# A change to a kernel

A Trainium2 kernel in raw Bass. Each change is traced through the code before it is run; then its result is given, and at the end why.

## The inputs

From the reference program:

~~~python
kernel_name = 'mk_flamingo_gated_d1_seqx_r8_b3f39c'
~~~

The reference program's inputs, by name, type and shape:

~~~text
x: float32 [16, 128, 256]
ctx_2048: float32 [16, 128, 256]
g_xattn: float32 [1]
g_ffn: float32 [1]
L0_xattn_ssm_kernel: float32 [16, 256]
L0_xattn_D: float32 [16]
L0_ffn_w_router: float32 [256, 32]
L0_ffn_corr_bias: float32 [32]
L0_ffn_gate_w: float32 [32, 256, 176]
L0_ffn_up_w: float32 [32, 256, 176]
L0_ffn_down_w: float32 [32, 176, 256]
L0_ffn_sh_gate_w: float32 [256, 352]
L0_ffn_sh_up_w: float32 [256, 352]
L0_ffn_sh_down_w: float32 [352, 256]
~~~

## The kernel

This version passes the check below. Parts that the changes do not touch are left out, as marked.

~~~python
import numpy as np
import concourse.bass as bass
from concourse import mybir
from contextlib import ExitStack
P = 128
B, HD, L = 16, 128, 256
NH, DH = 16, 8
BLK = L // P
GB = 4
NG = B // GB
HALF = NH // 2
NP = DH * (DH + 1) // 2
# ... lines 13 to 17 left out
M = 176
MH = M // 2
SHM = 2 * M
SHP = -(-SHM // P)
SHP_AT = [min(c * P, SHM - P) for c in range(SHP)]
T = B * HD
KC = L // P
# ... lines 25 to 33 left out
WGU_E = KC * 2 * M
# ... lines 35 to 37 left out
CTX_AT = EARLY * WGU_E
TOE_AT = CTX_AT + NG * BLK * HD * GB
XN_AT = TOE_AT + NH * L
PROD_AT = XN_AT + GB * L
PROD_H = BLK * HALF * NP * GB
CONV_AT = PROD_AT + 2 * PROD_H
CONV_H = HALF * BLK * NP * GB
PARTS = 4
assert BLK * GB * 2 * P <= CONV_H
Z_AT = CONV_AT + 2 * CONV_H
Z_SIZE = CELLS * DH * DH
TMP_AT = Z_AT + Z_SIZE
TMP_SIZE = 2432
WIDE_AT = TMP_AT + TMP_SIZE - 3 * P
WIDE_A_AT = WIDE_AT - 2 * P
# ... lines 53 to 61 stand in the diff
WD_MID = (TMP_AT - WD_AT) // WD_E // 2 * 2
WD_LAST = (X2T_AT - WD_AT) // WD_E // 2 * 2
assert WD_AT <= CONV_AT
WORK = 2048
NX = 4
NPICK = 24
YR = 16
XT_AT = 0
SG_AT = XT_AT + 2 * L
H_AT = SG_AT + 2 * M
HT_AT = H_AT + 2 * M
MASK_AT = HT_AT + 2 * L
TW_AT = MASK_AT + 2 * E
TE_AT = TW_AT + NPICK
assert TE_AT + NTILES <= WORK and NX <= GB
S = 3
# ... lines 78 to 83 left out
KNOWN = (NG - 1) * GB
# ... lines 85 to 90 left out
IN_RANGE = "the tile table is made on the chip with every value clamped to its range"
def build(nc, x, ctx_t, toeplitz, g_xattn, g_ffn, skip_d, w_router, corr_bias,
# ... lines 93 to 100 left out
    with ctx:
        def sb(name, shape, dt=fp32):
            return ctx.enter_context(nc.sbuf_tensor(name, shape, dt))
        def sem(name):
            return ctx.enter_context(nc.semaphore(name))
        arena_at = -(-nc.sbuf_base // 32) * 32
        arena = sb("arena", [P, ARENA])
# ... lines 108 to 111 left out
        shgu_sb = sb("shgu_sb", [P, KC, 2 * SHM])
        shd_sb = sb("shd_sb", [P, SHP, L])
# ... lines 114 to 118 left out
        ident = sb("ident", [P, P])
        bias_sb = sb("bias_sb", [P, E])
        skip_sb = sb("skip_sb", [P, NH])
        gates = sb("gates", [P, 2])
        before_b = sb("before_b", [P, P], bf16)
        ones_b = sb("ones_b", [P, P], bf16)
        mask_b = sb("mask_b", [P, NG, GB, E], bf16)
# ... lines 126 to 142 left out
        bank = [ctx.enter_context(nc.psum_tensor(f"bank{i}", [P, 512], fp32)) for i in range(8)]
        def win(t, at, dims, parts=P):
            return bass.AP(t, at, [[int(np.prod(t.shape[1:])), parts]] + [list(d) for d in dims])
        pay = [payload[:, :, :], payload_2[:, :, :]]
        router_sb = win(arena, ROUTER_AT, [[E, KC], [1, E]])
# ... lines 148 to 154 left out
        consts_done = sem("consts_done")
        iota_done = sem("iota_done")
        toe_done = sem("toe_done")
        tanh_done = sem("tanh_done")
        blank_done = sem("blank_done")
        blanks_stored = sem("blanks_stored")
        table_steps = sem("table_steps")
        norm_others_done = sem("norm_others_done")
        vstep = sem("vector_steps")
        norm_x_done, norm_done, xn_ready, qT_ready, q_ready = sem("norm_x_done"), sem("norm_done"), sem("xn_ready"), sem("qT_ready"), sem("q_ready")
        products_ready, conv_ready, conv_copied = sem("products_ready"), sem("conv_ready"), sem("conv_copied")
        pairs_summed, attn_ready = sem("pairs_summed"), sem("attn_ready")
        x2_ready, x2T_ready, x2T_copied = sem("x2_ready"), sem("x2T_ready"), sem("x2T_copied")
        logits_ready, scores_ready = sem("logits_ready"), sem("scores_ready")
        mask_ready, rank_ready, slots_ready = sem("mask_ready"), sem("rank_ready"), sem("slots_ready")
# ... lines 170 to 176 stand in the diff
        counts_ready, meta_ready, meta_spread, tables_ready = (
            sem("counts_ready"), sem("meta_ready"), sem("meta_spread"), sem("tables_ready"))
        meta_a_ready, meta_a_spread, tables_a_ready = sem("meta_a_ready"), sem("meta_a_spread"), sem("tables_a_ready")
        last_blank_stored = sem("last_blank_stored")
        early_in, last_in = sem("early_weights_in"), sem("last_weights_in")
        late_in = [sem(f"late_weights_in{i}") for i in range(2)]
        t_loaded = [sem(f"tile_loaded{i}") for i in range(NX)]
        t_xT, t_x, t_gu, t_silu, t_h = sem("t_xT"), sem("t_x"), sem("t_gu"), sem("t_silu"), sem("t_h")
        t_hT, t_hT_copied, t_y, t_y_copied = sem("t_hT"), sem("t_hT_copied"), sem("t_y"), sem("t_y_copied")
        t_masked, t_picked = sem("t_masked"), sem("t_picked")
        all_added = sem("all_added")
        t_added = [sem(f"tile_added{i}") for i in range(NX)]
        sums_in = [[sem(f"sum{i}_in{c}") for c in range(len(CHUNKS))] for i in range(S)]
        f_added, f_done = sem("final_added"), sem("final_done")
        out_stored = sem("out_stored")
# ... lines 192 to 199 left out
        def table_value(eng, table, at, high):
            return nc.values_load_multi_w_load_instructions(
                table[0:1, bass.ds(at, 1)], engines=[eng.engine], min_val=0, max_val=high,
# ... lines 203 to 206 left out
                return
            with eng.If(last <= n):
                ending(n)
            with eng.Else():
                next_block(n + 1)
                more_blocks(eng, last, n + 1, ending, next_block)
        tile_e = win(work, TE_AT, [[1, NTILES]])
        xT_half = lambda t, k: win(work, XT_AT + t % 2 * L + k * P, [[1, P]])
        hT_half = lambda t, c: win(work, HT_AT + t % 2 * L + c * P, [[1, P]], parts=MH)
        y_at = [(blank, 0)]
        y_at += [(b, i * L) for b, n in ((q_sb, 4), (shgu_sb, 5), (shd_sb, SHP), (shout, GB - 1)) for i in range(n)]
        y_row = lambda t: win(*y_at[t % YR], [[1, L]])
        pick_w = lambda t: win(work, TW_AT + t % NPICK, [[1, 1]])
        def shout_at(b):
# ... lines 221 to 226 stand in the diff
        def pairs(s, d):
            return win(arena, PROD_AT + s * PROD_H + PAIR_AT[d],
                       [[HALF * GB * NP, BLK], [NP, HALF * GB], [1, DH - d]])
        def load_up(eng, a, b, done):
            eng.dma_start(wgu[:, a * WGU_E:b * WGU_E].rearrange("p (e n) -> p e n", n=2 * WGU_E),
                          w_gu[a // 2:b // 2].rearrange("e p n -> p e n")).then_inc(done, 16)
        def load_down(eng, a, b, done):
            eng.dma_start(wd[:, a * WD_E:b * WD_E].rearrange("p (e n) -> p e n", n=2 * WD_E),
                          w_down[a // 2:b // 2].rearrange("e p n -> p e n")).then_inc(done, 16)
        GATES_IN, REST_IN = 16 * 2, 16 * 6
        def load_toe(eng, s):
            eng.dma_start(win(arena, TOE_AT + s * HALF * L, [[1, HALF * L]]),
                          toeplitz[:, s * HALF * L:(s + 1) * HALF * L]).then_inc(toe_in[s], 16)
        V_FIRST, V_LOOP = 28, 31
        @block.sync
        def _(sp):
# ... lines 243 to 247 left out
            sp.dma_start(win(arena, CTX_AT + CG, [[CG, NG - 1], [1, CG]]),
                         ctx_t[1:NG].rearrange("g p n -> p g n")).then_inc(rest_in, 16)
            sp.dma_start(bias_sb[:, :], corr_bias.partition_broadcast(P)).then_inc(rest_in, 16)
            sp.dma_start(router_sb[:, :, :], w_router.rearrange("(c p) e -> p c e", p=P)).then_inc(rest_in, 16)
            sp.dma_start(shgu_sb[:, :, 0:SHM], sh_gu[0].rearrange("(c p) m -> p c m", p=P)).then_inc(rest_in, 16)
            sp.dma_start(shgu_sb[:, :, SHM:2 * SHM], sh_gu[1].rearrange("(c p) m -> p c m", p=P)).then_inc(rest_in, 16)
            sp.dma_start(shd_sb[:, 0:SHP, :], sh_down.rearrange("(c p) n -> p c n", p=P)).then_inc(rest_in, 16)
# ... lines 255 to 264 left out
            def store_shared(g):
                for b in range(GB):
                    sp.wait_ge(sh_copied, g * GB + b + 1)
                    sp.dma_start(sums[0:T, :].rearrange("(p n) c -> p n c", n=B)[:, bass.ds(g * GB + b, 1), :],
                                 win(*shout_at(b), [[L, 1], [1, L]])).then_inc(sh_stored[b], 16)
            for g in range(NG - 2):
# ... lines 271 to 275 left out
            sp.wait_ge(conv_ready, NG * NH)
            for i, e in enumerate(range(EARLY, E, 2)):
                piece(i, load_up, e, e + 2)
            sp.wait_ge(attn_ready, 2 * NG)
            for i, e in enumerate(range(0, WD_MID, DOWN_PIECE)):
                piece(UP_PIECES + i, load_down, e, min(e + DOWN_PIECE, WD_MID))
            store_shared(NG - 2)
# ... lines 283 to 294 left out
            sp.wait_ge(payload_free, NG)
# ... lines 296 to 300 left out
            sp.wait_ge(payload_free, NG + 1)
# ... lines 302 to 313 left out
        def _(pool):
# ... lines 315 to 320 left out
            nc.gpsimd.memset(ident[:, :], 0.0)
            nc.gpsimd.memset(before_b[:, :], 0.0)
            link(nc.gpsimd.memset(ones_b[:, :], 1.0))
            nc.gpsimd.affine_select(out=ident[:, :], in_=ident[:, :], compare_op=ALU.not_equal, fill=1.0,
# ... lines 325 to 332 left out
            nc.gpsimd.tensor_scalar(list_b[:, :], iota_e[:, :], float(LIST // P), None, ALU.mult)
            link(nc.gpsimd.tensor_scalar(tile_at[:, :], iota_e[:, 0:T // P], float(P), None, ALU.mult))
            link(nc.gpsimd.tensor_scalar(tok_id[:, :], win(lane_dump, 0, [[0, B]]), float(B), None, ALU.mult))
            for p in pay:
                nc.gpsimd.memset(p[:, :, SCORE_END:ROW], 0.0)
            link(nc.gpsimd.tensor_tensor(tok_id[:, :], tok_id[:, :], iota_e[:, 0:B], ALU.add))
            nc.gpsimd.memset(blank[:, :], 0.0).then_inc(consts_done, 1)
            pool.wait_ge(consts_done, 1)
            nc.gpsimd.tensor_copy(blank[:, TOK_AT:TOK_AT + 1], dump[:, :]).then_inc(blank_done, 1)
            pool.wait_ge(blanks_stored, 48)
            pool.sem_inc(payload_free, 1)
            for g in range(NG):
                pool.wait_ge(slots_ready, g + 1)
                pool.sem_inc(held, 1)
                for b in range(GB):
                    for k in range(TOPK):
                        sent = (g * GB + b) * TOPK + k
                        if sent >= AHEAD:
# ... lines 351 to 357 stand in the diff
                            lists, bass.IndirectOffsetOnAxis(ap=slots[:, g % 2, b, k:k + 1], axis=0),
                            pay[g % 2][:, b, :], None).then_inc(scattered[sent % AHEAD], 16)
                for landed in scattered:
                    pool.wait_ge(landed, (g + 1) * (GB * TOPK // AHEAD * 16))
                pool.sem_inc(payload_free, 1)
            def add_tile(t):
                pool.wait_ge(t_y_copied, t + 1)
                pool.wait_ge(t_picked, t + 1)
                if t >= S:
                    pool.wait_ge(t_added[(t - S) % NX], nth(t - S))
                pool.sem_inc(held, 1)
                nc.gpsimd.indirect_dma_start(
                    sums, bass.IndirectOffsetOnAxis(ap=dest[:, t % NPICK:t % NPICK + 1], axis=0),
                    y_row(t), None, compute_op=ALU.add).then_inc(t_added[t % NX], 16)
# ... lines 372 to 380 left out
            for stored in sh_stored:
                pool.wait_ge(stored, 16 * (NG - 1))
# ... lines 383 to 389 left out
        def _(act):
            act.dma_start(skip_sb[:, :], skip_d.partition_broadcast(P)).then_inc(skip_in, 16)
            act.dma_start(gates[:, 0:1], g_xattn.partition_broadcast(P)).then_inc(gates_in, 16)
            act.dma_start(gates[:, 1:2], g_ffn.partition_broadcast(P)).then_inc(gates_in, 16)
            load_toe(act, 0)
            act.wait_ge(rows_in, 16)
            load_toe(act, 1)
            act.wait_ge(iota_done, 6)
            act.wait_ge(skip_in, 16)
            def scale_identity(s):
                for h in range(s * HALF, (s + 1) * HALF):
                    last = nc.scalar.activation(win(work, h * P, [[1, P]]), ident[:, :], ACT.Identity,
                                                scale=skip_sb[:, h:h + 1])
                last.then_inc(skip_done, 1)
            scale_identity(0)
            def group(g, attend, route):
                def empty_conv(heads):
                    for h in heads:
# ... lines 408 to 424 stand in the diff
                    else:
                        act.wait_ge(norm_x_done, 1)
                    for b in range(GB):
                        scale, bias = (norm_x[:, i, bass.ds((g + 1) * GB + b, 1)] for i in range(2))
                        last = nc.scalar.activation(win(arena, XN_AT + b * L, [[1, L]]), rows[:, bass.ds((g + 1) * GB + b, 1), :],
                                                    ACT.Identity, bias=bias, scale=scale)
                        if b % 2:
                            last.then_inc(xn_ready, 1)
                    if not route:
                        scale_identity(1)
                    for p in range(2):
                        act.wait_ge(qT_ready, (g + 1) * 2 + p + 1)
                        for b in range(2):
                            last = nc.scalar.copy(
                                win(q_sb, (2 * p + b) * DH, [[DH * GB, BLK], [BLK * DH * GB, NH], [1, DH]]),
# ... lines 440 to 447 stand in the diff
                    copy_shared(g - 1, GB - 1)
                if route:
                    act.wait_ge(norm_done, g + 1)
                    act.wait_ge(payload_free, max(1, g))
                    act.sem_inc(held, 1)
                    for b in range(GB):
                        last = nc.scalar.activation(pay[g % 2][:, b, 0:L], rows[:, bass.ds(g * GB + b, 1), :],
                                                    ACT.Identity, bias=norm[:, 1, b:b + 1], scale=norm[:, 0, b:b + 1])
                        if b % 2:
                            last.then_inc(x2_ready, 1)
                    for p in range(2):
                        act.wait_ge(x2T_ready, g * 2 + p + 1)
                        nc.scalar.copy(win(arena, X2T_AT + p * 512, [[1, 512]]), bank[p][:, :]).then_inc(x2T_copied, 1)
                    if attend:
                        empty_conv(range(HALF + 2, HALF + 4))
                    nc.scalar.activation(spare[:, :], lane[:, :], ACT.Sigmoid)
                    act.wait_ge(logits_ready, g + 1)
                    nc.scalar.activation(pay[g % 2][:, :, SCORE_AT:SCORE_END], win(bank[4], 0, [[E, GB], [1, E]]),
                                         ACT.Sigmoid).then_inc(scores_ready, 1)
                    silu(0)
# ... lines 468 to 479 stand in the diff
            nc.scalar.activation(gates[:, :], gates[:, :], ACT.Tanh).then_inc(tanh_done, 1)
            for g in range(NG - 1):
                group(g, True, True)
            group(NG - 1, False, True)
            act.wait_ge(tables_ready, 1)
            for stored in sh_stored:
                act.wait_ge(stored, 16 * (NG - 1))
            load_down(act, WD_MID, WD_LAST, last_in)
            act.wait_ge(sh_added, GB)
            load_down(act, WD_LAST, E, last_in)
            def silu(t):
                act.wait_ge(t_gu, t + 1)
                if t >= 2:
                    act.wait_ge(t_h, t - 1)
                nc.scalar.activation(win(work, SG_AT + t % 2 * M, [[1, M]]), bank[2 + t % 2][:, 0:M],
                                     ACT.Silu).then_inc(t_silu, 1)
            def copy_hT(t):
# ... lines 497 to 499 left out
                nc.scalar.copy(win(work, HT_AT + t % 2 * L, [[1, L]], parts=MH),
# ... lines 501 to 508 left out
            def tile_step(t):
                silu(t)
# ... lines 511 to 531 left out
        def _(dve):
            count = [0]
            def group(g, attend, route, start):
# ... lines 535 to 541 left out
                def layernorms(row, n, r, done):
# ... lines 543 to 550 left out
                    link(nc.vector.tensor_scalar(y.bitcast(i32), v.bitcast(i32), -0.5, float(0x5F3759DF),
                                                 ALU.mult, ALU.add))
                    for i in range(3):
                        link(nc.vector.tensor_tensor(z, y, y, ALU.mult))
                        link(nc.vector.scalar_tensor_tensor(z, z, -0.5, v, ALU.mult, ALU.mult))
                        link(nc.vector.scalar_tensor_tensor(r[:, 0, :] if i == 2 else y, z, 1.5, y, ALU.add, ALU.mult))
                    nc.vector.scalar_tensor_tensor(r[:, 1, :], moments[:, 0:n, 0], -1.0, r[:, 0, :],
                                                   ALU.mult, ALU.mult).then_inc(done, 1)
                def products():
                    for s in range(2):
                        for d in range(DH):
                            last = nc.vector.tensor_tensor(pairs(s, d), context(g + 1, s, 0, DH - d),
                                                           context(g + 1, s, d, DH - d), ALU.mult)
                        last.then_inc(products_ready, 1)
                        if not route:
# ... lines 566 to 570 left out
                def times_q(s, between=None):
# ... lines 572 to 575 left out
                    for d in range(DH):
                        y = win(arena, CONV_AT + s * CONV_H + PAIR_AT[d], [[NP, CELLS], [1, DH - d]])
                        if d == 3 and between:
                            between()
                        ways = ((0, d * DH + d), (d, (DH - d) % DH * DH)) if d else ((0, 0),)
                        for i0, z0 in ways:
                            last = nc.vector.tensor_tensor(
                                win(arena, Z_AT + z0, [[DH * DH, CELLS], [1, DH - d]]), y,
                                win(q_sb, q_at + i0, [[DH, CELLS], [1, DH - d]]), ALU.mult)
                    link(last)
                cell = DH * DH
                def sum_to_parts(s, pair):
                    low, high = (win(arena, Z_AT + o + pair * 2 * DH,
                                     [[BLK * GB * cell, HALF], [cell, BLK * GB], [DH, 2], [1, DH]])
                                 for o in (0, PARTS * DH))
                    return nc.vector.tensor_tensor(
                        win(*part_at(2 * pair, s * HALF * DH), [[DH, HALF], [2 * P, BLK * GB], [P, 2], [1, DH]]),
                        low, high, ALU.add)
# ... lines 594 to 609 stand in the diff
                    nc.vector.tensor_copy(pay[g % 2][:, :, TOK_AT], tok_id[:, bass.ds(g * GB, GB)])
                    at = [TMP_AT]
                    def tmp(*shape):
                        n = int(np.prod(shape))
                        o = at[0]
                        at[0] += n
                        return o
                    def flat(o, n, step=1):
                        return win(arena, o, [[step, n]])
                    scores = pay[g % 2][:, :, SCORE_AT:SCORE_END]
                    sfc = tmp(GB, E)
                    link(nc.vector.tensor_tensor(win(arena, sfc, [[E, GB], [1, E]]), scores,
                                                 win(bias_sb, 0, [[0, GB], [1, E]]), ALU.add))
                    NP2 = GB * E // 2
                    hi2, lo2 = tmp(NP2), tmp(NP2)
# ... lines 625 to 646 left out
                    link(nc.vector.tensor_scalar(flat(flag, G4), flat(marked, G4), MARKED, MARK, ALU.is_ge, ALU.mult))
# ... lines 648 to 653 left out
                    return tmp, at
                def place_rows(tmp, at):
# ... lines 656 to 658 left out
                    if g == NG - 2:
                        nc.vector.tensor_copy(count_a[:, :], bank[4][:, 2 * GB * E:(2 * GB + 1) * E])
                    link(nc.vector.scalar_tensor_tensor(win(arena, place, [[E, GB], [1, E]]),
                                                        win(bank[4], GB * E, [[E, GB], [1, E]]), 1.0,
                                                        mask_b[:, g, :, :], ALU.add, ALU.mult))
# ... lines 664 to 666 left out
                    assert at[0] <= KNOWN_AT
                    nc.vector.tensor_scalar(slots[:, g % 2, :, 0:TOPK], win(arena, slot_f, [[8, GB], [1, TOPK]]), -1.0,
                                            None, ALU.add).then_inc(slots_ready, 1)
                if not route:
                    layernorms(0, GB, norm_x[:, :, 0:GB], norm_x_done)
                    dve.wait_ge(ctx_in, 16)
                if attend:
                    products()
                if route:
                    for p in range(2):
                        dve.wait_ge(attn_ready, g * 2 + p + 1)
                        r = rows[:, bass.ds(g * GB + 2 * p, 2), :].rearrange("p b l -> p (b l)")
                        last = nc.vector.scalar_tensor_tensor(r, bank[p][:, :], gates[:, 0:1], r, ALU.mult, ALU.add)
                    link(last, hold=True)
                    layernorms(g * GB, GB, norm, norm_done)
                    if not attend:
                        describe_known(link)
                else:
                    dve.wait_ge(others_in, 16)
                    dve.wait_ge(norm_x_done, 1)
                    layernorms(GB, B - GB, norm_x[:, :, GB:B], norm_others_done)
                if attend:
                    times_q(0)
                    if not route:
                        dve.wait_ge(toe_done, 2)
                    sum_to_parts(0, 0)
                    if not route:
                        sum_rest(0)
                if route:
                    chosen = choose()
                    shared_times(0)
                    if attend:
                        sum_rest(0)
# ... lines 700 to 717 stand in the diff
                    if route:
# ... lines 719 to 726 stand in the diff
                def tmp(n):
                    at[0] += n
                    return at[0] - n
                def flat(o, n=1):
                    return win(arena, o, [[1, n]])
                PAD, FULL = E // 2, KNOWN * HD // P
                cmp = tmp(EA * FULL)
                run = [tmp(PAD + E), tmp(PAD + E)]
                upto = tmp(1 + E)
                past, pn, ex, first, off, high, meta = tmp(E), tmp(E), tmp(1), tmp(1), tmp(1), tmp(1), tmp(2)
                assert at[0] <= WIDE_A_AT
                nc.vector.memset(flat(run[0], PAD + E), 0.0)
                nc.vector.memset(flat(run[1], PAD), 0.0)
                nc.vector.memset(flat(upto), 0.0)
# ... lines 741 to 752 left out
                link(nc.vector.tensor_tensor(flat(pn, E), flat(past, E), taken_a[:, :], ALU.mult))
# ... lines 754 to 757 left out
                nc.vector.tensor_scalar(flat(high), flat(ex), -float(LIST), float(E * LIST), ALU.mult, ALU.add)
                link(nc.vector.tensor_scalar(flat(off), lane[:, :], flat(first), float(P), ALU.subtract, ALU.mult))
                link(nc.vector.tensor_tensor(flat(off), flat(off), flat(high), ALU.min))
                link(nc.vector.scalar_tensor_tensor(flat(meta), flat(ex), float(LIST), flat(off), ALU.mult, ALU.add))
# ... lines 762 to 769 left out
            def describe_tiles(between):
# ... lines 771 to 775 left out
                at = [TMP_AT]
                def tmp(n):
                    at[0] += n
                    return at[0] - n
# ... lines 780 to 788 left out
                chain(nc.vector.tensor_tensor(win(arena, cmp, [[T // P, E], [1, T // P]]), win(arena, cnt, [[1, E], [0, T // P]]),
                                              win(tile_at, 0, [[0, E], [1, T // P]]), ALU.is_gt))
                chain(nc.vector.tensor_reduce(flat(nt, E), win(arena, cmp, [[T // P, E], [1, T // P]]), AX, ALU.add))
                chain(nc.vector.tensor_tensor(flat(nt, E), flat(nt, E), taken_a[:, :], ALU.subtract))
                chain(nc.vector.tensor_copy(flat(run[0] + PAD, E), flat(nt, E)))
                s, src = 1, 0
                while s < E:
                    chain(nc.vector.tensor_tensor(flat(run[1 - src] + PAD, E), flat(run[src] + PAD, E),
                                                  flat(run[src] + PAD - s, E), ALU.add))
                    s, src = 2 * s, 1 - src
                nc.vector.tensor_scalar(tile_code[:, NTILES:NTILES + 1], flat(run[src] + PAD + E - 1), -float(BEYOND), None,
                                        ALU.add)
                past, pn, full, ex, first, n_e, last_e, skip, a_e = (
                    tmp(E), tmp(E), tmp(E), tmp(1), tmp(1), tmp(1), tmp(1), tmp(E), tmp(1))
# ... lines 803 to 809 stand in the diff
                chain(nc.vector.tensor_reduce(flat(last_e), flat(past, E), AX, ALU.max))
                chain(nc.vector.tensor_scalar(flat(past, E), iota_e[:, :], flat(ex), None, ALU.is_equal))
                nc.vector.tensor_tensor(flat(skip, E), flat(past, E), taken_a[:, :], ALU.mult)
                chain(nc.vector.tensor_tensor(flat(pn, E), flat(past, E), flat(cnt, E), ALU.mult))
# ... lines 814 to 819 stand in the diff
                chain(nc.vector.tensor_tensor(flat(start), flat(off), flat(top), ALU.min))
                chain(nc.vector.scalar_tensor_tensor(flat(meta), flat(ex), float(LIST), flat(start), ALU.mult, ALU.add))
                chain(nc.vector.tensor_tensor(flat(meta + 1), flat(ex), flat(last_e), ALU.min))
                chain(nc.vector.tensor_tensor(flat(meta + 2), flat(off), flat(start), ALU.subtract))
                assert at[0] <= WIDE_AT
                nc.vector.tensor_copy(win(arena, WIDE_AT, [[P, 3], [1, P]]), win(arena, meta, [[1, 3], [0, P]])).then_inc(meta_ready, 1)
            def spread_tables():
                dve.wait_ge(meta_spread, 1)
                nc.vector.tensor_copy(tile_row[:, NA:NTILES], bank[1][:, 0:P])
                nc.vector.tensor_copy(tile_code[:, NA:NTILES], bank[1][:, P:2 * P])
                nc.vector.tensor_copy(tile_e[:, NA:NTILES], bank[1][:, P:2 * P])
                nc.vector.tensor_scalar(tile_dump[:, NA:NTILES], bank[1][:, 2 * P:3 * P], lane[:, 0:1], dump[:, 0:1],
                                        ALU.is_gt, ALU.mult).then_inc(tables_ready, 1)
            dve.wait_ge(rows_in, 16)
# ... lines 834 to 838 left out
            for g in range(NG - 1):
                steps = group(g, True, True, g * V_LOOP + V_FIRST)
                assert steps == V_LOOP, steps
            group(NG - 1, False, True, V_FIRST + (NG - 1) * V_LOOP)
            dve.wait_ge(tables_ready, 1)
            dve.wait_ge(sh_added, GB)
# ... lines 845 to 849 left out
            def pick(t):
                dve.wait_ge(t_loaded[t % NX], nth(t))
                mask = win(work, MASK_AT + t % 2 * E, [[1, E]])
                nc.vector.scalar_tensor_tensor(mask, iota_e[:, :], tile_e[:, t:t + 1], payload[:, t % NX, SCORE_AT:SCORE_END],
                                               ALU.is_equal, ALU.mult).then_inc(t_masked, 1)
# ... lines 855 to 860 left out
            def times(t):
# ... lines 862 to 864 left out
                nc.vector.tensor_tensor(win(work, H_AT + t % 2 * M, [[1, M]]), win(work, SG_AT + t % 2 * M, [[1, M]]),
                                        bank[2 + t % 2][:, M:2 * M], ALU.mult).then_inc(t_h, 1)
# ... lines 867 to 878 left out
            for i in range(S - 1):
                for c, (lo, hi) in enumerate(CHUNKS):
# ... lines 881 to 884 left out
                    nc.vector.scalar_tensor_tensor(r, win(arena, (i * B + lo) * L, [[1, (hi - lo) * L]]), gates[:, 1:2], r,
                                                   ALU.mult, ALU.add).then_inc(f_added, 1)
            for c, (lo, hi) in enumerate(CHUNKS):
# ... lines 888 to 890 left out
                nc.vector.scalar_tensor_tensor(end, end, gates[:, 1:2], rows[:, lo:hi, :].rearrange("p b l -> p (b l)"),
                                               ALU.mult, ALU.add).then_inc(f_done, 1)
        @block.tensor
        def _(pe):
# ... lines 895 to 897 left out
            x2T = lambda b, k: win(arena, X2T_AT + (b * KC + k) * P, [[1, P]])
            CB = NP * GB
            def group(g, attend, route):
                def convolve(s, heads):
                    pe.wait_ge(products_ready, (g + 1) * 2 + s + 1)
                    if not route:
# ... lines 904 to 912 left out
                def attention():
                    pe.wait_ge(pairs_summed, g * 2 + 2)
                    for p in range(2):
                        for b in range(2):
                            for k in range(BLK):
                                for r in range(PARTS):
                                    tensor, at = part_at(r, (k * GB + 2 * p + b) * 2 * P)
                                    last = nc.tensor.matmul(bank[p][:, (b * BLK + k) * P:(b * BLK + k + 1) * P],
                                                            win(tensor, at, [[1, P]]), ident[:, :], is_transpose=True,
                                                            start=(r == 0), stop=(r == PARTS - 1))
                        last.then_inc(attn_ready, 1)
                def transpose_rows(source, made, count, to, ready):
                    for p in range(2):
                        pe.wait_ge(made, count(p))
                        for b in range(2):
                            for k in range(KC):
# ... lines 929 to 971 stand in the diff
                    shared_down(g - 1, GB - 1)
                if attend and route:
                    convolve(1, range(2, 3))
                if route:
                    transpose_rows(lambda b, k: pay[g % 2][:, b, k * P:(k + 1) * P],
                                   x2_ready, lambda p: g * 2 + p + 1, 0, x2T_ready)
                    if attend:
                        convolve(1, range(3, 4))
                    pe.wait_ge(x2T_copied, g * 2 + 2)
                    for b in range(GB):
                        for k in range(KC):
                            last = nc.tensor.matmul(bank[4][:, b * E:(b + 1) * E], x2T(b, k), router_sb[:, k, :],
                                                    start=(k == 0), stop=(k == KC - 1))
                    last.then_inc(logits_ready, 1)
                    if attend:
                        pe.wait_ge(q_ready, (g + 1) * 2 + 2)
                    else:
                        pe.wait_ge(meta_a_ready, 1)
                        for c in range(2):
                            last = nc.tensor.matmul(bank[1][:, c * NA:(c + 1) * NA], win(arena, WIDE_A_AT + c * P, [[1, P]]),
                                                    ident[:, 0:NA], start=True, stop=True)
                        last.then_inc(meta_a_spread, 1)
                    shared_up(0)
                if attend and route:
                    convolve(1, range(HALF // 2, HALF))
# ... lines 997 to 1004 stand in the diff
                    for seen in range(g * GB):
                        nc.tensor.matmul(rank(0), ones_b[:, :], each_b(mask_b, seen * E, GB), start=False, stop=False)
                    pe.wait_ge(mask_ready, g + 1)
                    for b in range(GB - 1):
                        nc.tensor.matmul(rank(b + 1), ones_b[:, :], each_b(mask_b, (g * GB + b) * E, GB - 1 - b),
                                         start=False, stop=False)
                    last = nc.tensor.matmul(rank(0), before_b[:, :], win(mask_b, g * GB * E, [[1, GB * E]]),
                                            start=False, stop=True)
                    if g == NG - 2:
                        for seen in range(KNOWN):
                            last = nc.tensor.matmul(bank[4][:, 2 * GB * E:(2 * GB + 1) * E], ones_b[:, :],
                                                    win(mask_b, seen * E, [[1, E]]), start=(seen == 0),
                                                    stop=(seen == KNOWN - 1))
                    last.then_inc(rank_ready, 1)
                    if not attend:
                        for seen in range(B):
# ... lines 1021 to 1043 stand in the diff
            for g in range(NG - 1):
                group(g, True, True)
            group(NG - 1, False, True)
            pe.wait_ge(tables_ready, 1)
            def xT(t):
                pe.wait_ge(t_loaded[t % NX], nth(t))
                if t >= 2:
                    pe.wait_ge(t_x, t - 1)
                for k in range(KC):
                    last = nc.tensor.transpose(bank[t % 2][:, k * P:(k + 1) * P],
                                               payload[:, t % NX, k * P:(k + 1) * P], ident[:, :])
                last.then_inc(t_xT, 1)
            def gate_up(t, e):
                if t == NA:
                    pe.wait_ge(last_in, 32)
# ... lines 1059 to 1061 left out
                for k in range(KC):
                    last = nc.tensor.matmul(bank[2 + t % 2][:, 0:2 * M], xT_half(t, k),
                                            wgu[:, bass.ds(e * WGU_E + k * 2 * M, 2 * M)],
                                            start=(k == 0), stop=(k == KC - 1))
                last.then_inc(t_gu, 1)
            def hT(t):
# ... lines 1068 to 1070 left out
                for c in range(2):
                    last = nc.tensor.transpose(bank[4 + t % 2][0:MH, c * P:(c + 1) * P],
                                               win(work, H_AT + t % 2 * M + c * MH, [[1, MH]]), ident[:, :])
# ... lines 1074 to 1108 left out
def toeplitz_layout(kern):
    kern = np.asarray(kern)
    padded = np.concatenate([np.zeros((NH, P), kern.dtype), kern], axis=1)
    at = P + np.arange(L)[None, :] - np.arange(P)[:, None]
    return np.ascontiguousarray(padded[:, at].transpose(1, 0, 2)).reshape(P, NH * L)
def shared_down_layout(down):
    down = np.asarray(down)
    whole = (SHP - 1) * P
    again = np.zeros((SHP * P - SHM, L), down.dtype)
    return np.concatenate([down[:whole], again, down[whole:]])
def kernel(x, ctx_2048, g_xattn, g_ffn, L0_xattn_ssm_kernel, L0_xattn_D, L0_ffn_w_router,
# ... lines 1120 to 1123 left out
    c = np.asarray(ctx_2048).reshape(NG, GB, NH, DH, BLK, P).transpose(0, 5, 4, 2, 1, 3)
    gu = np.stack([np.asarray(L0_ffn_gate_w), np.asarray(L0_ffn_up_w)], axis=2)
    gu = gu.reshape(E // 2, 2, KC, P, 2 * M).transpose(0, 3, 1, 2, 4)
    dn = np.asarray(L0_ffn_down_w).reshape(E // 2, 2, 2, MH, L).transpose(0, 3, 1, 2, 4)
    arrays = {
        "x": np.asarray(x),
        "ctx_t": c.reshape(NG, P, BLK * HD * GB),
# ... lines 1131 to 1145 left out
~~~

## The check

Each version is built for the chip and then run in the instruction-level simulator with its race detector on. The run must end, and the outputs must be finite and agree with the reference within bounds. A version can fail by a data race, a semaphore race, a deadlock, NaN or inf, wrong values, a read of memory that it has not written, or a refusal by the build. The simulator fills memory that was never written with NaN and refuses most reads of bytes that still belong to an earlier tile.

## Change 1, to the kernel above

~~~diff
--- before.py
+++ after.py
@@ -53,9 +53,8 @@
 KNOWN_AT = TMP_AT + 1024
 X2T_AT = TMP_AT + TMP_SIZE
 SILU_AT = X2T_AT + GB * L
-HS_AT = SILU_AT + SHM
-HST_AT = HS_AT + SHM
-SHOUT_AT = HST_AT + 4 * P
+HST_AT = SILU_AT
+SHOUT_AT = HST_AT + SHP * GB * P
 ROUTER_AT = SHOUT_AT + L
 assert ROUTER_AT + KC * E <= ARENA
 STATS_AT, MOMENTS_AT, NEWTON_AT = TMP_AT, TMP_AT + 6 * B, TMP_AT + 8 * B
@@ -170,7 +169,7 @@
         scattered = [sem(f"scattered{i}") for i in range(AHEAD)]
         payload_free = sem("payload_free")
         gate_ready, silu_ready, sh_h_ready = sem("gate_ready"), sem("silu_ready"), sem("sh_h_ready")
-        sh_hT_ready, sh_hT_copied = sem("sh_hT_ready"), sem("sh_hT_copied")
+        up_ready = sem("up_ready")
         sh_ready, sh_copied = sem("sh_ready"), sem("sh_copied")
         sh_stored = [sem(f"sh_stored{b}") for b in range(GB)]
         sh_added = sem("sh_added")
@@ -221,6 +220,11 @@
             return (shout, b * L) if b < GB - 1 else (arena, SHOUT_AT)
         def part_at(r, at):
             return (work, r * P + at) if r < 2 else (arena, CONV_AT + (r - 2) * P + at)
+        GATE_BANK, UP_BANK, DOWN_BANK = (5, 7, 5), 6, (4, 7)
+        def sh_hT(c, b=0, n=GB):
+            return win(arena, HST_AT + (c * GB + b) * P, [[1, n * P]])
+        def sh_out(b):
+            return bank[DOWN_BANK[b % 2]][:, 0:L]
         def context(g, s, i, n):
             return win(arena, CTX_AT + g * BLK * HD * GB + s * HALF * DH * GB + i,
                        [[HD * GB, BLK], [DH, HALF * GB], [1, n]])
@@ -351,7 +355,7 @@
                             pool.wait_ge(scattered[sent % AHEAD], sent // AHEAD * 16)
                         nth_of = b * TOPK + k
                         if g == NG - 1 and 0 < nth_of < GB * TOPK // 2:
-                            pool.wait_ge(sh_h_ready, g * GB + 1 + nth_of // 3)
+                            pool.wait_ge(sh_h_ready, g * SHP + 1 + nth_of // 4)
                         elif g == NG - 1 and nth_of:
                             pool.wait_ge(t_xT, 1 + (nth_of - GB * TOPK // 2) // 2)
                         nc.gpsimd.indirect_dma_start(
@@ -408,17 +412,14 @@
                         act.wait_ge(conv_ready, (g + 1) * NH + h + 1)
                         nc.scalar.copy(win(arena, CONV_AT + h * BLK * NP * GB, [[1, BLK * NP * GB]]),
                                        bank[2 + h % 2][:, 0:BLK * NP * GB]).then_inc(conv_copied, 1)
-                def silu(b):
-                    act.wait_ge(gate_ready, g * GB + b + 1)
-                    nc.scalar.activation(win(arena, SILU_AT, [[1, SHM]]), bank[5][:, 0:SHM], ACT.Silu).then_inc(silu_ready, 1)
-                def copy_sh_hT(g, b):
-                    act.wait_ge(sh_hT_ready, g * GB + b + 1)
-                    nc.scalar.copy(win(arena, HST_AT, [[1, SHP * P]]), bank[7][:, 0:SHP * P]).then_inc(sh_hT_copied, 1)
+                def silu(c):
+                    act.wait_ge(gate_ready, g * SHP + c + 1)
+                    nc.scalar.activation(sh_hT(c), bank[GATE_BANK[c]][:, :], ACT.Silu).then_inc(silu_ready, 1)
                 def copy_shared(g, b):
                     if g:
                         act.wait_ge(sh_stored[b], 16 * g)
                     act.wait_ge(sh_ready, g * GB + b + 1)
-                    nc.scalar.copy(win(*shout_at(b), [[1, L]]), bank[4][:, 0:L]).then_inc(sh_copied, 1)
+                    nc.scalar.copy(win(*shout_at(b), [[1, L]]), sh_out(b)).then_inc(sh_copied, 1)
                 if attend:
                     if route:
                         act.wait_ge(norm_others_done, 1)
@@ -440,8 +441,6 @@
                                 win(bank[5 + p], b * L, [[P, BLK], [DH, NH], [1, DH]]))
                         last.then_inc(q_ready, 1)
                     empty_conv(range(HALF))
-                if route and g:
-                    copy_sh_hT(g - 1, GB - 1)
                 if attend and route:
                     empty_conv(range(HALF, HALF + 2))
                 if route and g:
@@ -468,12 +467,10 @@
                 if attend:
                     empty_conv(range(HALF + 4 if route else HALF, NH))
                 if route:
-                    for b in range(GB):
-                        if b < GB - 1 or not attend:
-                            copy_sh_hT(g, b)
-                        if b + 1 < GB:
-                            silu(b + 1)
-                        if b < GB - 1 and attend:
+                    for c in range(1, SHP):
+                        silu(c)
+                    if attend:
+                        for b in range(GB - 1):
                             copy_shared(g, b)
             group(-1, True, False)
             act.wait_ge(gates_in, GATES_IN)
@@ -594,16 +591,14 @@
                 def sum_rest(s):
                     sum_to_parts(s, 1).then_inc(pairs_summed, 1)
                     dve.wait_ge(pairs_summed, (g + 1) * 2 + s + 1)
-                def shared_times(b):
-                    dve.wait_ge(silu_ready, g * GB + b + 1)
-                    if b:
-                        dve.wait_ge(sh_hT_ready, g * GB + b)
-                    nc.vector.tensor_tensor(win(arena, HS_AT, [[1, SHM]]), win(arena, SILU_AT, [[1, SHM]]),
-                                            bank[6][:, 0:SHM], ALU.mult).then_inc(sh_h_ready, 1)
+                def shared_times(c):
+                    dve.wait_ge(silu_ready, g * SHP + c + 1)
+                    dve.wait_ge(up_ready, g * SHP + c + 1)
+                    nc.vector.tensor_tensor(sh_hT(c), sh_hT(c), bank[UP_BANK][:, :], ALU.mult).then_inc(sh_h_ready, 1)
                 def add_shared(b):
                     dve.wait_ge(sh_ready, g * GB + b + 1)
                     r = rows[:, g * GB + b, :]
-                    nc.vector.scalar_tensor_tensor(r, bank[4][:, 0:L], gates[:, 1:2], r, ALU.mult,
+                    nc.vector.scalar_tensor_tensor(r, sh_out(b), gates[:, 1:2], r, ALU.mult,
                                                    ALU.add).then_inc(sh_added, 1)
                 def choose():
                     dve.wait_ge(scores_ready, g + 1)
@@ -700,18 +695,10 @@
                     if not attend:
                         spread_known()
                     place_rows(*chosen)
-                    if not attend:
-                        shared_times(1)
                 if route and not attend:
-                    add_shared(0)
-                    def meanwhile():
-                        shared_times(2)
-                        add_shared(1)
-                    describe_tiles(meanwhile)
+                    describe_tiles(lambda c: shared_times(c))
                     spread_tables()
-                    for b in range(2, GB):
-                        if b == 3:
-                            shared_times(3)
+                    for b in range(GB):
                         add_shared(b)
                 if attend:
                     times_q(1, (lambda: shared_times(1)) if route else None)
@@ -719,8 +706,6 @@
                         shared_times(2)
                     sum_to_parts(1, 0)
                     sum_rest(1)
-                    if route:
-                        shared_times(3)
                 return count[0]
             def describe_known(link):
                 at = [KNOWN_AT]
@@ -803,7 +788,7 @@
                 chain(nc.vector.tensor_scalar(flat(full, E), flat(nt, E), 0.0, None, ALU.is_gt))
                 chain(nc.vector.tensor_scalar(flat(past, E), flat(run[src] + PAD, E), lane[:, 0:1], None, ALU.is_le))
                 chain(nc.vector.tensor_tensor(flat(pn, E), flat(past, E), flat(nt, E), ALU.mult))
-                between()
+                between(1)
                 nc.vector.tensor_reduce(flat(ex), flat(past, E), AX, ALU.add)
                 chain(nc.vector.tensor_reduce(flat(first), flat(pn, E), AX, ALU.add))
                 chain(nc.vector.tensor_tensor(flat(past, E), flat(full, E), iota_e[:, :], ALU.mult))
@@ -814,6 +799,7 @@
                 nc.vector.tensor_reduce(flat(a_e), flat(skip, E), AX, ALU.add)
                 chain(nc.vector.tensor_reduce(flat(n_e), flat(pn, E), AX, ALU.add))
                 chain(nc.vector.tensor_tensor(flat(first), flat(first), flat(a_e), ALU.subtract))
+                between(2)
                 off, top, start, meta = tmp(1), tmp(1), tmp(1), tmp(3)
                 chain(nc.vector.tensor_scalar(flat(off), lane[:, :], flat(first), float(P), ALU.subtract, ALU.mult))
                 chain(nc.vector.tensor_scalar(flat(top), flat(n_e), -float(P), 0.0, ALU.add, ALU.max))
@@ -929,43 +915,35 @@
                                 last = nc.tensor.transpose(bank[to + p][:, (b * KC + k) * P:(b * KC + k + 1) * P],
                                                            source(2 * p + b, k), ident[:, :])
                         last.then_inc(ready, 1)
-                def shared_up(b):
-                    if b:
-                        pe.wait_ge(sh_h_ready, g * GB + b)
-                    for half in range(2):
+                def shared_up(c):
+                    for half, to in ((0, GATE_BANK[c]), (1, UP_BANK)):
+                        if c and half:
+                            pe.wait_ge(sh_h_ready, g * SHP + c)
                         for k in range(KC):
-                            last = nc.tensor.matmul(bank[5 + half][:, 0:SHM], x2T(b, k),
-                                                    shgu_sb[:, k, half * SHM:(half + 1) * SHM],
+                            at = half * SHM + SHP_AT[c]
+                            last = nc.tensor.matmul(bank[to][:, :], shgu_sb[:, k, at:at + P],
+                                                    win(arena, X2T_AT + k * P, [[KC * P, GB], [1, P]]),
                                                     start=(k == 0), stop=(k == KC - 1))
-                    last.then_inc(gate_ready, 1)
-                def shared_hT(g, b):
-                    pe.wait_ge(sh_h_ready, g * GB + b + 1)
-                    if b:
-                        pe.wait_ge(sh_hT_copied, g * GB + b)
+                        last.then_inc(up_ready if half else gate_ready, 1)
+                def shared_down(g, b):
+                    if b >= 2:
+                        if g == NG - 1:
+                            pe.wait_ge(sh_added, b - 1)
+                        else:
+                            pe.wait_ge(sh_copied, g * GB + b - 1)
                     for c in range(SHP):
-                        last = nc.tensor.transpose(bank[7][:, c * P:(c + 1) * P],
-                                                   win(arena, HS_AT + SHP_AT[c], [[1, P]]), ident[:, :])
-                    last.then_inc(sh_hT_ready, 1)
-                def shared_down(g, b):
-                    pe.wait_ge(sh_hT_copied, g * GB + b + 1)
-                    if b and g == NG - 1:
-                        pe.wait_ge(sh_added, b)
-                    elif b:
-                        pe.wait_ge(sh_copied, g * GB + b)
-                    for c in range(SHP):
-                        last = nc.tensor.matmul(bank[4][:, 0:L], win(arena, HST_AT + c * P, [[1, P]]),
-                                                shd_sb[:, c, :], start=(c == 0), stop=(c == SHP - 1))
+                        pe.wait_ge(sh_h_ready, g * SHP + c + 1)
+                        last = nc.tensor.matmul(sh_out(b), sh_hT(c, b, 1), shd_sb[:, c, :],
+                                                start=(c == 0), stop=(c == SHP - 1))
                     last.then_inc(sh_ready, 1)
                 if route:
                     attention()
                 if attend:
                     if route and g:
-                        pe.wait_ge(sh_h_ready, g * GB)
+                        pe.wait_ge(sh_h_ready, g * SHP)
                     transpose_rows(lambda b, k: win(arena, XN_AT + b * L + k * P, [[1, P]]),
                                    xn_ready, lambda p: (g + 1) * 2 + p + 1, 5, qT_ready)
                     convolve(0, range(HALF))
-                if route and g:
-                    shared_hT(g - 1, GB - 1)
                 if attend and route:
                     convolve(1, range(0, 2))
                 if route and g:
@@ -997,8 +975,6 @@
                 elif attend:
                     convolve(1, range(HALF))
                 if route:
-                    if not attend:
-                        shared_hT(g, 0)
                     rank = lambda b: bank[4][:, (GB + b) * E:2 * GB * E]
                     each_b = lambda t, at, n: win(t, at, [[0, n], [1, E]])
                     nc.tensor.matmul(rank(0), ones_b[:, :], each_b(list_b, 0, GB), start=True, stop=False)
@@ -1021,23 +997,18 @@
                             last = nc.tensor.matmul(bank[0][:, 0:E], ones_b[:, :], win(mask_b, seen * E, [[1, E]]),
                                                     start=(seen == 0), stop=(seen == B - 1))
                         last.then_inc(counts_ready, 1)
-                    if attend:
-                        shared_hT(g, 0)
                     shared_up(1)
+                    shared_up(2)
                     pe.wait_ge(slots_ready, g + 1)
                     for b in range(GB - 1 if attend else GB):
                         shared_down(g, b)
-                        if b + 2 == GB and not attend:
+                        if b == 0 and not attend:
                             pe.wait_ge(meta_ready, 1)
                             pe.wait_ge(tables_a_ready, 1)
                             for c in range(3):
                                 last = nc.tensor.matmul(bank[1][:, c * P:(c + 1) * P], win(arena, WIDE_AT + c * P, [[1, P]]),
                                                         ident[:, :], start=True, stop=True)
                             last.then_inc(meta_spread, 1)
-                        if b + 1 < (GB - 1 if attend else GB):
-                            shared_hT(g, b + 1)
-                        if b + 2 < GB:
-                            shared_up(b + 2)
             pe.wait_ge(iota_done, 6)
             group(-1, True, False)
             pe.wait_ge(rest_in, REST_IN)
~~~

### Trace

1. Hunks in order.
- Layout: `HST_AT = SILU_AT`, size `SHP * GB * P`; `SHOUT_AT` and `ROUTER_AT` move.
- Semaphores: `sh_hT_ready` and `sh_hT_copied` go; `up_ready` comes.
- New names: `GATE_BANK` (5, 7, 5), `UP_BANK` 6, `DOWN_BANK` (4, 7), `sh_hT`, `sh_out`.
- Pool pacing: `sh_h_ready >= g * SHP + 1 + nth_of // 4`.
- ScalarE: `silu(c)` writes `sh_hT(c)` from the gate bank; `copy_sh_hT` goes; `copy_shared` reads `sh_out(b)`; the tail runs `silu(1)`, `silu(2)`, then copies 0 to 2.
- VectorE: `shared_times(c)` works in place and reads bank 6; `add_shared` reads `sh_out(b)`; the last group calls `between(1)`, `between(2)`; `shared_times(3)` goes.
- TensorE: `shared_up(c)` fills whole banks; `shared_hT` goes; `shared_down` has new waits; the q-transpose wait becomes `g * SHP`; the `meta_spread` matmuls move to `b == 0`.

2. Space and shapes. SHM = 352, SHP = 3, SHP_AT = [0, 128, 224]. The region from `SILU_AT` was 352 + 352 + 512 = 1216 words and is now 3·4·128 = 1536, a growth of 320 words. `ARENA` is left out, so `assert ROUTER_AT + KC * E <= ARENA` cannot be summed. The stationary slice ends at most at 352 + 224 + 128 = 704 = 2·SHM. The moving operand `[[256, 4], [1, 128]]` gives 512 fp32 columns, exactly the one-bank limit in the Trainium skill, "PSUM — Partial Sum Buffer". `shared_times` has one PSUM input. All operands are legal.

3. Values. Chunk 2 covers rows 224 to 351 and repeats 224 to 255. `shared_down_layout` places 384 − 352 = 32 zero rows at the start of chunk 2, so the repeat adds nothing. `sh_hT(c, b, 1)` is [m, token], the lhsT form needed, and `silu(c)` writes it before any read.

4. Counts. `gate_ready`, `up_ready`, `silu_ready` and `sh_h_ready` each rise 3 per group. With g = 3 the pool wait is 10 + `nth_of // 4`; `sh_h_ready` ends at 12, so `nth_of` must stay at or below 11. `TOPK` is left out. The old target 13 + `nth_of // 3` ≤ 16 sets the same bound of 11, so the new target is reachable.

5. Gate banks. Does `shared_up(1)` overwrite bank 7 under a reader? The previous reader is `copy_shared(g - 1, 3)`, which precedes the `x2_ready` increments on ScalarE; TensorE waits `x2_ready` first. Does `shared_up(2)` overwrite bank 5 under `silu(0)`? Its gate half has no wait, but the up half of `shared_up(1)` waited `sh_h_ready >= g*3 + 1`, which follows `silu_ready >= g*3 + 1`. Bank 6 is rewritten only after `sh_h_ready >= g*3 + c`. All three close.

6. `sh_hT` reuse. `silu(0)` of group g overwrites chunk 0, last read by `shared_down(g - 1, 3)`. It waits `gate_ready` from a later matmul, and "TensorE: Matmul & The Clock Gate" states that matmuls complete in program order. Closed.

7. Down banks. b = 0 goes to bank 4 after `pe.wait_ge(slots_ready, g + 1)`, as the rank reads require. b = 1 goes to bank 7, last read by `silu(1)`, covered by the `sh_h_ready >= g*3 + 3` wait inside b = 0. b = 2 waits `sh_copied >= 4g + 1` (copy of b = 0). The deferred b = 3, called as `shared_down(g - 1, 3)`, waits `4(g-1) + 2` (copy of b = 1). In the last group the waits are `sh_added` 1 and 2. These are sound.

8. Which waits left with the old form? The old `shared_down(g - 1, 3)` waited `sh_copied >= 4(g-1) + 3`, the copy of b = 2 out of bank 4. The new wait is one lower, and b = 2 still sits in bank 4. The next TensorE write to bank 4 is the logits matmul of group g. It follows `x2T_copied >= 2g + 2`, incremented by ScalarE copies issued long after `copy_shared(g - 1, 2)`, with `act.wait_ge(sh_stored[3], ...)` (from g = 2 on) and `sh_ready` waits between. The Trainium skill gives ScalarE a strict FIFO queue, which orders these reads. The logits against b = 3 now use different banks, 4 and 7. Closed.

9. Q transposes write banks 5 and 6 after `sh_h_ready >= 3g`, the last product of group g − 1, which also follows `silu(2)`. `shared_up(0)` waits `q_ready` in attending groups. In g = 3 it relies on `sh_h_ready >= 9`, already awaited in `shared_down(2, 0)`.

10. Deadlock, attending group g = 0. VectorE runs `choose`, `shared_times(0)`, `place_rows`, then `times_q(1)` with `shared_times(1)` inside, `shared_times(2)`, the sums. TensorE runs ranks, `shared_up(1)` (needs product 0), `shared_up(2)` (needs product 1), `slots_ready`, downs. Product 1 needs `silu(1)`, which follows the `empty_conv` copies, whose convolutions precede the ranks. Product 2 needs `up_ready >= 3`, which needs only product 1. The copies wait on `sh_stored[b]` of the earlier group only. No cycle appears, and g = 1, 2 repeat with offsets of 3 and 4.

11. Deadlock, last group g = 3. TensorE increments `counts_ready` before `shared_up(1)`. `between(1)` needs `up_ready >= 11`, which needs product 10, done earlier. `between(2)` needs `up_ready >= 12`, which needs product 11. `shared_down(3, 0)` needs 12 and `slots_ready`, both ahead of `meta_ready`. Then `meta_spread`, `spread_tables`, and `add_shared(0..3)` alternate with downs 2 and 3. ScalarE's `silu(1)` and `silu(2)` precede its `tables_ready` wait. The chain completes.

12. Do the inserted `shared_times` calls disturb VectorE neighbours? `between(1)` stands where `between()` stood, after a chained instruction. `between(2)` follows `chain(... flat(first) ...)` and touches neither `first` nor the temporaries. Neither call uses `link`, so `V_LOOP` = 31 is unchanged. The in-place product reads and writes the same pattern after a `silu_ready` wait.

13. Earlier `meta_spread` write to bank 1. It still waits `tables_a_ready`, the end of the earlier bank 1 reads. `add_shared(b)` overwrites `rows` after ScalarE's reads, ordered through `x2_ready` and `sh_ready`.

14. Late weight loads. `load_down(act, WD_LAST, E, ...)` covers the `X2T`/`HST` area after `sh_added >= 4`, which follows the last down matmul. `copy_shared(2, 3)` to the moved `SHOUT_AT` is stored before `sh_stored >= 48`. The tile loop's VectorE side waits `sh_added`. TensorE's `hT` on banks 4 and 5 follows `t_h`, on left-out lines, which VectorE raises only after that wait.

15. Weighing. No printed line shows a fault. The riskiest new access is the unguarded gate write of `shared_up(2)` into bank 5, closed by `pe.wait_ge(sh_h_ready, g * SHP + c)` in `shared_up(1)`. The remaining risks are the unseen `ARENA` bound on 320 more words and any unseen use of bank 7. The forecast is a pass.

Verdict before the run: it passes the check (chance of passing: 77 in 100).

### Result

The version failed with a data race.

~~~text
PsumBankConflict: PSUM bank conflict (core 0): Activation READ(bank4) and the earlier PE WRITE(bank4) both use PSUM bank 4, partitions 0-31, and nothing orders them: the earlier instruction is PE instruction #476 and engine Activation is only synchronized with PE instructions through #463.
Prior Instruction I-8566 :  PE Matmult out=[dt.float32@bank4_set+128:[[512, 128], [1, 128]]] in=[dt.bfloat16@mask_b_set+160:[[512, 128], [0, 4], [1, 32]], dt.bfloat16@ones_b_set:[[128, 128], [1, 128]]] start_tensor_calc=False stop_tensor_calc=False tile_size=(128, 128) tile_position=(0, 0) 
Current Instruction I-3588 : ACT Activation wait:S[logits_ready]>=4 out=[dt.float32@payload_2_set+257:[[1216, 128], [304, 4], [1, 32]]] in=[dt.float32@bank4_set:[[512, 128], [1, 128]], 0, 1, 0] func=ActivationFunctionType.Sigmoid  update:S[scores_ready]++1
~~~

## Trying a fix

The message pairs ScalarE's Sigmoid read of the logits in bank 4 (`logits_ready` >= 4, so g = 3) with PE #476, which writes bank 4 from column 128. Its mask offset 160 = 5·32 makes it the `seen` = 5 matmul into `rank(0)`. Counting back, `seen` = 0 is #471, `list_b` #470, `shared_up(0)` #466 to #469, the two meta matmuls #464 and #465, and the last logits matmul #463. Nothing after #463 makes TensorE wait for that read. Before the change `shared_hT(g, 0)` stood there when `not attend`; its `sh_h_ready` wait covered product 0, hence `silu(0)` and the Sigmoid before it. Removing that call set off the race; `mask_ready` comes too late. The repair needs a wait before the `list_b` matmul. `scores_ready` is raised by the reader itself. Attending groups likely get this order from `convolve`; the same line makes it explicit there.

~~~diff
--- before.py
+++ after.py
@@ -976,4 +976,5 @@
                     convolve(1, range(HALF))
                 if route:
+                    pe.wait_ge(scores_ready, g + 1)
                     rank = lambda b: bank[4][:, (GB + b) * E:2 * GB * E]
                     each_b = lambda t, at, n: win(t, at, [[0, n], [1, E]])
~~~

Every rank matmul now follows the Sigmoid that raises `scores_ready` to g + 1. That Sigmoid needs only `logits_ready` and earlier ScalarE work, so no cycle appears. The next increment follows a later logits matmul, which TensorE issues after this wait, so the count is safe. The other early writes, banks 5 to 7 and bank 1, keep their printed waits. The remaining risk is a second fault in the last group's tail or in left-out tile-loop lines. Chance of passing: 84 in 100.

The patched version passed the check.

The pass confirms that `pe.wait_ge(scores_ready, g + 1)` cures the reported race; the patched version was not run on a chip. The change's banks and layout stay. In the last group the rank matmuls can no longer overlap the Sigmoid. The line also runs in attending groups, where no run showed a need; that `convolve` orders them was a guess at left-out lines. No other place to mend shows.

## Why change 1 failed

The rule comes from the Trainium skill, "PSUM — Partial Sum Buffer": two engines on one bank × quadrant collide even on disjoint columns, so the rank columns being apart from the logits gives no protection. A chip is harmed when the two overlap: that page reports status 1004 and wrong data for the colliding reader (chip not run).

The trace in hindsight. Step 1 noted only "`shared_hT` goes" and never listed the wait that left with each call. Step 8 asked "Which waits left with the old form?" but covered `shared_down` alone. Step 7 checked only the down writes into bank 4, and step 11 examined the last group for deadlock only. The assumption was that `shared_hT` guarded just the deleted buffers. Reading TensorE's last group from `logits_ready` to `rank(0)` shows `meta_a_ready` as the only printed wait in between.

Step 9 holds for g = 3: the q copies of group 2 precede `silu(2)` on ScalarE, and `sh_h_ready >= 9` follows both `silu(2)`, the last read of bank 5, and the last product of group 2, the last read of bank 6. Step 15's "No printed line shows a fault" is false, since the Sigmoid and the rank matmuls are both printed, and it ranked bank 5 as the riskiest access instead of bank 4.

To carry over. When a change deletes a call that waits, list its waits and check what the same engine does after each call site, branch by branch, against other engines' accesses that those waits ordered. In PSUM, compare by bank and quadrant, reads and writes alike, even at disjoint columns.
